# A change to a kernel

A Trainium2 kernel in Tile for eight cores. Each change is traced through the code before it is run; then its result is given, and at the end why.

## The inputs

From the reference program:

~~~python
kernel_name = 'mk_decoder_preln_d1_seqx_r4_11f102'
~~~

The reference program's inputs, by name, type and shape, before any split over the cores:

~~~text
x: bfloat16 [32, 256, 256]
ctx_1024: bfloat16 [32, 256, 256]
L0_attn_ln1_w: bfloat16 [256]
L0_attn_ln1_b: bfloat16 [256]
L0_attn_ln2_w: bfloat16 [256]
L0_attn_ln2_b: bfloat16 [256]
L0_attn_att_tmk: bfloat16 [1, 1, 256]
L0_attn_att_tmv: bfloat16 [1, 1, 256]
L0_attn_att_tmr: bfloat16 [1, 1, 256]
L0_attn_time_decay: bfloat16 [256]
L0_attn_time_first: bfloat16 [256]
L0_attn_Wk: bfloat16 [256, 256]
L0_attn_Wv: bfloat16 [256, 256]
L0_attn_Wr: bfloat16 [256, 256]
L0_attn_Wo: bfloat16 [256, 256]
L0_attn_ffn_tmk: bfloat16 [1, 1, 256]
L0_attn_ffn_tmr: bfloat16 [1, 1, 256]
L0_attn_Wkey: bfloat16 [1024, 256]
L0_attn_Wrec: bfloat16 [256, 256]
L0_attn_Wval: bfloat16 [256, 1024]
L0_ffn_U1: bfloat16 [256, 64]
L0_ffn_V1: bfloat16 [64, 1024]
L0_ffn_b1: bfloat16 [1024]
L0_ffn_U2: bfloat16 [1024, 64]
L0_ffn_V2: bfloat16 [64, 256]
L0_ffn_b2: bfloat16 [256]
~~~

## The kernel

This version passes the check below.

~~~python
import numpy as np
import concourse.bass as bass
from concourse import mybir
from concourse.masks import make_identity
F = mybir.ActivationFunctionType
A = mybir.AluOpType
X = mybir.AxisListType.X
BF = mybir.dt.bfloat16
FP = mybir.dt.float32
EPS = 1e-5
P = 128
NS = 4
T = 256
SKEW = 4
C = 256
CORES = ("core_a", "core_b", "hbm")
def input_shard_spec():
    return {"x": (CORES, None, None), "ctx_1024": (CORES, None, None)}
def _tables():
    p = np.arange(P)
    r = p // 16
    mask = np.zeros((1, 512), np.float32)
    mp = np.zeros((P, 7, 256), np.float32)
    for L in range(1, 8):
        mask[0, (8 + L) * 8:(8 + L) * 8 + L] = -1e18
        mask[0, 128 + L * 8:128 + L * 8 + 8 - L] = -1e18
        for c in range(P):
            mp[c, L - 1, 128 + c if c // 16 >= L else (8 - L) * 16 + c] = 1.0
    mask[0, 256:448] = mask[0, 0:192]
    e8 = np.zeros((P, 8), np.float32)
    e8[p, r] = 1.0
    return mask, mp.reshape(P, -1), e8
def kernel(tc, ins, outs):
    nc = tc.nc
    V, G, S, PE = nc.vector, nc.gpsimd, nc.scalar, nc.tensor
    lp = nc.allow_low_precision(reason="bf16 activations, fp32 accumulation")
    lp.__enter__()
    I = {k.replace("L0_attn_", "a_").replace("L0_ffn_", "f_"): v for k, v in ins.items()}
    x, ctx = I["x"], I["ctx_1024"]
    out = outs[0]
    from contextlib import ExitStack
    es = ExitStack()
    with es:
        cp = es.enter_context(tc.sbuf_pool(name="const", bufs=1))
        wk = es.enter_context(tc.sbuf_pool(name="work", bufs=2))
        pmm = es.enter_context(tc.psum_pool(name="pmm", bufs=1))
        turn = [0]
        def prep_tag():
            turn[0] = (turn[0] + 1) % 4
            return ("wk2", "wk3", "res2", "res3")[turn[0]]
        dr = es.enter_context(tc.tile_pool(name="dr", bufs=2, space=bass.MemoryType.DRAM))
        ident = cp.tile([P, P], BF, name="ident")
        make_identity(nc, ident[:])
        wn = {}
        def load_w(nm):
            R, K = I[nm].shape
            if R * K > 65536:
                t = wk.tile([P, R // P, K], BF, name="n_" + nm, tag="pw")
            else:
                t = cp.tile([P, R // P, K], BF, name="n_" + nm)
            nc.sync.dma_start(out=t[:], in_=I[nm].rearrange("(o p) k -> p o k", p=P))
            wn[nm] = t
        xts = []
        def load_x(s):
            xt = cp.tile([P, 2, C], BF, name=f"xt{s}")
            nc.sync.dma_start(out=xt[:], in_=x[s].rearrange("(i p) c -> p i c", p=P))
            xts.append(xt)
        rows = cp.tile([32, P], BF, name="rows")
        vec = {}
        nrow = 0
        load_x(0)
        for nm in ("a_Wk", "a_Wv", "a_Wr"):
            load_w(nm)
        for k, nm in enumerate(("a_ln1_w", "a_ln1_b", "a_ln2_w", "a_ln2_b", "a_att_tmk", "a_att_tmv", "a_att_tmr",
                                "a_ffn_tmk", "a_ffn_tmr", "a_time_decay", "a_time_first", "f_b1")):
            ap = I[nm]
            if len(ap.shape) == 3:
                ap = ap[0, 0]
            n = ap.shape[0] // P
            (nc.scalar if k % 2 else G).dma_start(out=rows[nrow:nrow + n, :], in_=ap.rearrange("(h p) -> h p", p=P))
            vec[nm] = (nrow, n)
            nrow += n
        for s in range(1, NS):
            load_x(s)
        load_w("a_Wo")
        cts = cp.tile([P, NS * 2, C], BF, name="cts")
        for s in range(NS):
            nc.scalar.dma_start(out=cts[:, 2 * s:2 * s + 2, :], in_=ctx[s].rearrange("(i p) c -> p i c", p=P))
        for nm in ("a_Wkey", "a_Wrec", "a_Wval"):
            load_w(nm)
        mask_d, mp_d, e8_d = (nc.inline_tensor(t, name=f"tbl{k}") for k, t in enumerate(_tables()))
        maskt = cp.tile([1, 512], BF, name="maskt")
        G.dma_start(maskt[:], mask_d[:])
        e8 = cp.tile([P, 8], BF, name="e8")
        G.dma_start(e8[:], e8_d[:])
        mpt = cp.tile([P, 7, 256], BF, name="mpt")
        G.dma_start(mpt[:], mp_d[:].rearrange("p (a b) -> p a b", a=7))
        u1 = cp.tile([P, 2, 64], BF, name="u1")
        nc.sync.dma_start(out=u1[:], in_=I["f_U1"].rearrange("(o p) k -> p o k", p=P))
        v1 = cp.tile([64, 1024], BF, name="v1")
        nc.sync.dma_start(out=v1[:], in_=I["f_V1"][:, :])
        u2 = cp.tile([P, 8, 64], BF, name="u2")
        nc.sync.dma_start(out=u2[:], in_=I["f_U2"].rearrange("(o p) k -> p o k", p=P))
        v2 = cp.tile([65, C], BF, name="v2")
        nc.sync.dma_start(out=v2[0:64, :], in_=I["f_V2"][:, :])
        nc.sync.dma_start(out=v2[64:65, :], in_=I["f_b2"].rearrange("(o p) -> o p", o=1))
        ones = cp.tile([1, P], BF, name="ones")
        V.memset(ones[:], 1.0)
        neghalf = cp.tile([P, 4], FP, name="neghalf")
        V.memset(neghalf[:], -0.5)
        pv = pmm.tile([P, 32], BF, name="pv", tag=prep_tag())
        PE.transpose(pv[:, :nrow], rows[:nrow, :], ident[:nrow, :nrow])
        vecs = cp.tile([P, 32], FP, name="vecs")
        V.tensor_copy(vecs[:, :nrow], pv[:, :nrow])
        def vc(nm, h):
            a, n = vec[nm]
            return vecs[:, a + h:a + h + 1]
        om = cp.tile([P, 5, 2], FP, name="om")
        a0 = vec["a_att_tmk"][0]
        V.tensor_scalar(om[:].rearrange("p a b -> p (a b)"), vecs[:, a0:a0 + 10], -1.0, 1.0, A.mult, A.add)
        wdec = cp.tile([P, 2], FP, name="wdec")
        a0 = vec["a_time_decay"][0]
        S.activation(wdec[:], vecs[:, a0:a0 + 2], F.Exp)
        V.tensor_scalar(wdec[:], wdec[:], -1.0, None, A.mult)
        uh = cp.tile([P, 2], FP, name="uh")
        a0 = vec["a_time_first"][0]
        V.tensor_scalar(uh[:], vecs[:, a0:a0 + 2], 0.5, None, A.mult)
        def wtrans(nm, c):
            t = wn[nm]
            R = t.shape[1]
            for o0 in range(0, R, 4):
                n = min(4, R - o0)
                ps = pmm.tile([P, 512], BF, name="wtp", tag=prep_tag())
                for o in range(n):
                    PE.transpose(ps[:, o * P:(o + 1) * P], t[:, o0 + o, c * P:(c + 1) * P], ident[:])
                yield o0 * P, ps, n * P
        W = {}
        def wpair(nm, mixi, mixname):
            R = wn[nm].shape[1] * P
            wa = cp.tile([P, 2, R], BF, name="wa_" + nm)
            wb = cp.tile([P, 2, R], BF, name="wb_" + nm)
            W[nm] = (wa, wb)
            for c in range(2):
                for c0, ps, n in wtrans(nm, c):
                    V.tensor_scalar(wa[:, c, c0:c0 + n], ps[:, :n], vc(mixname, c), None, A.mult)
                    S.activation(wb[:, c, c0:c0 + n], ps[:, :n], F.Copy, scale=om[:, mixi, c:c + 1])
                    yield
        def wsingle(nm, K, scale):
            wa = cp.tile([P, K // P, wn[nm].shape[1] * P], BF, name="wt_" + nm)
            W[nm] = wa
            for c in range(K // P):
                for c0, ps, n in wtrans(nm, c):
                    S.activation(wa[:, c, c0:c0 + n], ps[:, :n], F.Copy, scale=scale)
                    yield
        ct = cp.tile([P, 16, NS * T], BF, name="ct")
        def cprep():
            for s in range(NS):
                for h in range(2):
                    ps = pmm.tile([P, 512], BF, name="ctp", tag=prep_tag())
                    for i in range(2):
                        PE.transpose(ps[:, i * P:(i + 1) * P], cts[:, 2 * s + i, h * P:(h + 1) * P], ident[:])
                    S.activation(ct[:, 8 - h, s * T:(s + 1) * T], ps[:, :T], F.Copy)
                if s % 2 == 1:
                    cs = slice((s - 1) * T, (s + 1) * T)
                    for j in range(1, 8):
                        nc.sync.dma_start(out=ct[0:P - 16 * j, j - 1, cs], in_=ct[16 * j:P, 8, cs])
                        nc.sync.dma_start(out=ct[P - 16 * j:P, j - 1, cs], in_=ct[0:16 * j, 7, cs])
                    for L in range(1, 8):
                        nc.sync.dma_start(out=ct[0:16 * L, 8 + L, cs], in_=ct[0:16 * L, 8, cs])
                        nc.sync.dma_start(out=ct[16 * L:P, 8 + L, cs], in_=ct[0:P - 16 * L, 8, cs])
                yield
        def prep():
            yield from cprep()
            yield from wsingle("a_Wo", 256, 0.5)
            yield from wpair("a_Wrec", 4, "a_ffn_tmr")
            yield from wpair("a_Wkey", 3, "a_ffn_tmk")
            yield from wsingle("a_Wval", 1024, 0.5)
        for nm, mixi, mixname in (("a_Wk", 0, "a_att_tmk"), ("a_Wv", 1, "a_att_tmv"), ("a_Wr", 2, "a_att_tmr")):
            for _ in wpair(nm, mixi, mixname):
                pass
        def stats(src, nm):
            st = wk.tile([P, 2, 6], FP, name="st_" + nm)
            mv = wk.tile([P, 2, 2], FP, name="mv_" + nm)
            for i in range(2):
                V.bn_stats(st[:, i, :], src[:, i, :])
            for i in range(2):
                V.bn_aggr(mv[:, i, :], st[:, i, :])
            return mv
        def normed(src, mv, nm):
            rs = wk.tile([P, 2, 2], FP, name="rs_" + nm)
            mr = wk.tile([P, 2], FP, name="mr_" + nm)
            G.tensor_scalar(rs[:, 0, :], mv[:, :, 1], EPS, None, A.add)
            G.tensor_scalar(mr[:], mv[:, :, 0], -1.0, None, A.mult)
            G.tensor_tensor(rs[:, 0, :], rs[:, 0, :], neghalf[:, :2], A.pow)
            G.tensor_tensor(rs[:, 1, :], mr[:], rs[:, 0, :], A.mult)
            n = wk.tile([P, 2, C], BF, name="n_" + nm)
            for i in range(2):
                S.activation(n[:, i, :], src[:, i, :], F.Identity, bias=rs[:, 1, i:i + 1], scale=rs[:, 0, i:i + 1])
            return n
        def feat_major(n, nm, s):
            ps = pmm.tile([P, 2, T], BF, name="tp_" + nm, tag=f"wk{s}")
            for h in range(2):
                for i in range(2):
                    PE.transpose(ps[:, h, i * P:(i + 1) * P], n[:, i, h * P:(h + 1) * P], ident[:])
            return ps
        def chain(s):
            xt = xts[s]
            mv = stats(xt, "1")
            rs = wk.tile([P, 2, 2], FP, name="rs1")
            V.tensor_scalar(rs[:, 0, :], mv[:, :, 1], EPS, None, A.add)
            V.tensor_scalar(rs[:, 1, :], mv[:, :, 1], 1.0 + EPS, EPS * EPS, A.mult, A.add)
            yield
            G.tensor_tensor(rs[:].rearrange("p a b -> p (a b)"), rs[:].rearrange("p a b -> p (a b)"), neghalf[:, :4], A.pow)
            yield
            nmr = wk.tile([P, 2], FP, name="nmr")
            V.scalar_tensor_tensor(nmr[:], mv[:, :, 0], -1.0, rs[:, 0, :], A.mult, A.mult)
            nmr1 = wk.tile([P, 2], FP, name="nmr1")
            V.scalar_tensor_tensor(nmr1[:], mv[:, :, 0], -1.0, rs[:, 1, :], A.mult, A.mult)
            n0 = wk.tile([P, 2, C], BF, name="n0")
            n1 = wk.tile([P, 2, C], BF, name="n1")
            for i in range(2):
                S.activation(n1[:, i, :], xt[:, i, :], F.Identity, bias=nmr1[:, i:i + 1], scale=rs[:, 1, i:i + 1])
            yield
            ps = feat_major(n1, "1", s)
            h1 = wk.tile([P, 2, T + 2], BF, name="h1")
            for h in range(2):
                G.memset(h1[:, h, 0:2], 0.0)
                S.activation(h1[:, h, 2:], ps[:, h, :], F.Identity, bias=vc("a_ln1_b", h), scale=vc("a_ln1_w", h))
            def mixmm(ps, wab, hb, m0, N=P):
                for c in range(2):
                    PE.matmul(ps, lhsT=wab[0][:, c, m0:m0 + N], rhs=hb[:, c, 2:], start=c == 0, stop=False)
                    PE.matmul(ps, lhsT=wab[1][:, c, m0:m0 + N], rhs=hb[:, c, 1:T + 1], start=False, stop=c == 1)
            yield
            pk = pmm.tile([P, 2, T], FP, name="pk", tag=f"wk{s}")
            for m in range(2):
                mixmm(pk[:, m, :], W["a_Wk"], h1, m * P)
            ks = wk.tile([P, 2, T], FP, name="ks")
            S.activation(ks[:], pk[:], F.Copy)
            yield
            pvv = pmm.tile([P, 2, T], FP, name="pvv", tag=f"res{s}")
            for m in range(2):
                mixmm(pvv[:, m, :], W["a_Wv"], h1, m * P)
            vs = wk.tile([P, 2, T], BF, name="vs")
            S.activation(vs[:], pvv[:], F.Copy)
            pr = pmm.tile([P, 2, T], FP, name="pr", tag=f"wk{s}")
            for m in range(2):
                mixmm(pr[:, m, :], W["a_Wr"], h1, m * P)
            thr = wk.tile([P, 2, T], BF, name="thr")
            S.activation(thr[:], pr[:], F.Tanh, scale=0.5)
            yield
            pp = wk.tile([P, 2, T + 1], FP, name="pp")
            G.memset(pp[:, :, 0:1], -1e38)
            for h in range(2):
                V.tensor_tensor_scan(pp[:, h, 1:], wdec[:, h:h + 1].to_broadcast([P, T]), ks[:, h, :], -1e38, A.add, A.max)
            yield
            z1 = wk.tile([P, 2, T], BF, name="z1")
            z2 = wk.tile([P, 2, T], BF, name="z2")
            z3 = wk.tile([P, 2, T], BF, name="z3")
            G.tensor_tensor(z1[:], pp[:, :, 0:T], pp[:, :, 1:], A.subtract)
            G.tensor_tensor(z2[:], ks[:], pp[:, :, 1:], A.subtract)
            G.tensor_tensor(z3[:], ks[:], pp[:, :, 0:T], A.subtract)
            yield
            e1, th, e2 = z1, z3, z2
            for h in range(2):
                S.activation(e1[:, h, :], z1[:, h, :], F.Exp, bias=wdec[:, h:h + 1])
                S.activation(th[:, h, :], z3[:, h, :], F.Tanh, bias=uh[:, h:h + 1], scale=0.5)
            S.activation(e2[:], z2[:], F.Exp)
            e2v = wk.tile([P, 2, T], BF, name="e2v")
            V.tensor_tensor(e2v[:], e2[:], vs[:], A.mult)
            yield
            ab = wk.tile([P, 2, 2, T + 2], BF, name="ab")
            G.memset(ab[:, :, :, 0:1], 0.0)
            for h in range(2):
                V.tensor_tensor_scan(ab[:, 0, h, 1:T + 1], e1[:, h, :], e2v[:, h, :], 0.0, A.mult, A.add)
                V.tensor_tensor_scan(ab[:, 1, h, 1:T + 1], e1[:, h, :], e2[:, h, :], 0.0, A.mult, A.add)
            yield
            s1 = wk.tile([P, 2, T], BF, name="s1")
            sv = wk.tile([P, 2, 2, T], BF, name="sv")
            V.tensor_scalar(s1[:], th[:], -0.5, 0.5, A.mult, A.add)
            V.tensor_scalar(sv[:, 1], th[:], 0.5, 0.5, A.mult, A.add)
            V.tensor_tensor(sv[:, 0], sv[:, 1], vs[:], A.mult)
            nd = wk.tile([P, 2, 2, T], BF, name="nd")
            for k in range(2):
                V.tensor_tensor(nd[:, k], ab[:, k, :, 0:T], s1[:], A.mult)
            V.tensor_tensor(nd[:], nd[:], sv[:], A.add)
            yield
            rd = wk.tile([P, 2, T], BF, name="rd")
            V.reciprocal(rd[:], nd[:, 1])
            V.tensor_scalar(thr[:], thr[:], 1.0, None, A.add)
            yy = wk.tile([P, 2, T], BF, name="yy")
            V.tensor_tensor(yy[:], nd[:, 0], thr[:], A.mult)
            V.tensor_tensor(yy[:], yy[:], rd[:], A.mult)
            yield
            for i in range(2):
                S.activation(n0[:, i, :], xt[:, i, :], F.Identity, bias=nmr[:, i:i + 1], scale=rs[:, 0, i:i + 1])
            res = pmm.tile([P, 2, C], FP, name="res", tag=f"res{s}")
            for i in range(2):
                for c in range(2):
                    PE.matmul(res[:, i, :], lhsT=yy[:, c, i * P:(i + 1) * P], rhs=W["a_Wo"][:, c, :], start=i + c == 0, stop=False, skip_group_check=True)
            PE.matmul(res[:], lhsT=ident[:], rhs=n0[:], start=False, stop=True, skip_group_check=True)
            yield
            mv = stats(res, "2")
            n2 = normed(res, mv, "2")
            yield
            ps = feat_major(n2, "2", s)
            h2 = wk.tile([P, 2, T + 2], BF, name="h2")
            for h in range(2):
                G.memset(h2[:, h, 0:2], 0.0)
                S.activation(h2[:, h, 2:], ps[:, h, :], F.Identity, bias=vc("a_ln2_b", h), scale=vc("a_ln2_w", h))
            yield
            prec = pmm.tile([P, 2, C], FP, name="prec", tag=f"wk{s}")
            for i in range(2):
                for c in range(2):
                    PE.matmul(prec[:, i, :], lhsT=h2[:, c, 2 + i * P:2 + (i + 1) * P], rhs=W["a_Wrec"][0][:, c, :], start=c == 0, stop=False)
                    PE.matmul(prec[:, i, :], lhsT=h2[:, c, 1 + i * P:1 + (i + 1) * P], rhs=W["a_Wrec"][1][:, c, :], start=False, stop=c == 1)
            thc = wk.tile([P, 2, C], BF, name="thc")
            S.activation(thc[:], prec[:], F.Tanh, scale=0.5)
            yield
            kk = wk.tile([P, 8, T], BF, name="kk", tag="kk", bufs=3)
            for g in range(4):
                yield
                pkk = pmm.tile([P, 2, T], FP, name="pkk", tag=f"wk{s}")
                for m in range(2):
                    mixmm(pkk[:, m, :], W["a_Wkey"], h2, (2 * g + m) * P)
                S.activation(kk[:, 2 * g:2 * g + 2, :], pkk[:], F.Relu)
                if g % 2:
                    S.activation(kk[:, 2 * g:2 * g + 2, :], kk[:, 2 * g:2 * g + 2, :], F.Square)
                else:
                    V.tensor_tensor(kk[:, 2 * g:2 * g + 2, :], kk[:, 2 * g:2 * g + 2, :], kk[:, 2 * g:2 * g + 2, :], A.mult)
            yield
            pkv = pmm.tile([P, 2, C], FP, name="pkv", tag=f"wk{s}")
            for i in range(2):
                for c in range(8):
                    PE.matmul(pkv[:, i, :], lhsT=kk[:, c, i * P:(i + 1) * P], rhs=W["a_Wval"][:, c, :], start=c == 0, stop=c == 7)
            yield
            gk = wk.tile([P, 2, C], BF, name="gk")
            V.scalar_tensor_tensor(gk[:], thc[:], 1.0, pkv[:], A.add, A.mult)
            PE.matmul(res[:], lhsT=ident[:], rhs=xt[:], start=False, stop=False, skip_group_check=True)
            PE.matmul(res[:], lhsT=ident[:], rhs=gk[:], start=False, stop=True, skip_group_check=True)
            yield
            mv = stats(res, "3")
            n3 = normed(res, mv, "3")
            yield
            ps = feat_major(n3, "3", s)
            qT = wk.tile([P, 2, T], BF, name="qT")
            V.tensor_copy(qT[:], ps[:])
            cseq = ct[:, :, s * T:(s + 1) * T]
            yield
            prod = wk.tile([P, 24, T], BF, name="prod", tag="big")
            for a in range(0, 16, 4):
                V.tensor_tensor(prod[:, a:a + 4, :], cseq[:, a:a + 4, :], qT[:, 1:2, :].to_broadcast([P, 4, T]), A.mult)
            for a in range(0, 8, 4):
                V.tensor_tensor(prod[:, 16 + a:20 + a, :], cseq[:, 8 + a:12 + a, :], qT[:, 0:1, :].to_broadcast([P, 4, T]), A.mult)
            yield
            sc = pmm.tile([P, 2, 256], FP, name="sc", tag=f"wk{s}")
            PE.matmul(sc[:], lhsT=ones[:], rhs=maskt[:], start=True, stop=True)
            for i in range(2):
                for jj in range(24):
                    k = jj if jj <= 16 else 40 - jj
                    PE.matmul(sc[:, i, k * 8:k * 8 + 8], lhsT=prod[:, jj, i * P:(i + 1) * P], rhs=e8[:], start=False, stop=jj == 23, skip_group_check=True)
            yield
            nm = wk.tile([P, 2, 16], BF, name="nm")
            V.tensor_reduce(nm[:, :, 0:8], sc[:, :, 0:128].rearrange("p i (j r) -> p i r j", r=8), axis=X, op=A.max, negate=True)
            V.tensor_reduce(nm[:, :, 8:16], sc[:, :, 128:192].rearrange("p i (j r) -> p i r j", r=8), axis=X, op=A.max, negate=True)
            for i in range(2):
                PE.matmul(sc[:, i, 0:128], lhsT=ident[:], rhs=nm[:, i:i + 1, 0:8].to_broadcast([P, 16, 8]), start=False, stop=False, skip_group_check=True)
                PE.matmul(sc[:, i, 128:192], lhsT=ident[:], rhs=nm[:, i:i + 1, 8:16].to_broadcast([P, 8, 8]), start=False, stop=True, skip_group_check=True)
            yield
            pe = wk.tile([P, 2, 192], BF, name="pe")
            S.activation(pe[:], sc[:, :, 0:192], F.Exp, scale=0.25)
            yield
            sm = wk.tile([P, 2, 16], FP, name="sm")
            V.tensor_reduce(sm[:, :, 0:8], pe[:, :, 0:128].rearrange("p i (j r) -> p i r j", r=8), axis=X, op=A.add)
            V.tensor_reduce(sm[:, :, 8:16], pe[:, :, 128:192].rearrange("p i (j r) -> p i r j", r=8), axis=X, op=A.add)
            rsm = wk.tile([P, 2, 16], BF, name="rsm")
            V.reciprocal(rsm[:], sm[:])
            V.tensor_tensor(pe[:, :, 0:128].rearrange("p i (j r) -> p i j r", r=8), pe[:, :, 0:128].rearrange("p i (j r) -> p i j r", r=8),
                            rsm[:, :, 0:8].unsqueeze(2).to_broadcast([P, 2, 16, 8]), A.mult)
            V.tensor_tensor(pe[:, :, 128:192].rearrange("p i (j r) -> p i j r", r=8), pe[:, :, 128:192].rearrange("p i (j r) -> p i j r", r=8),
                            rsm[:, :, 8:16].unsqueeze(2).to_broadcast([P, 2, 8, 8]), A.mult)
            pem = pe[:, :, 72:128].rearrange("p i (l r) -> p i l r", r=8)[:, :, :, 0:7]
            V.tensor_tensor(pem, pem, pe[:, :, 143:192].rearrange("p i (l r) -> p i l r", r=7), A.add)
            yield
            pt = pmm.tile([P, 2, T], BF, name="pt", tag=f"wk{s}")
            for i in range(2):
                PE.transpose(pt[:, 0, i * P:(i + 1) * P], pe[:, i, 0:128], ident[:])
                PE.transpose(pt[0:8, 1, i * P:(i + 1) * P], pe[:, i, 128:136], ident[:])
            pu = wk.tile([P, 2, T], BF, name="pu")
            V.tensor_copy(pu[:, 0, :], pt[:, 0, :])
            S.activation(pu[0:8, 1, :], pt[0:8, 1, :], F.Copy)
            du = dr.tile([8, 17, T], BF, name="du")
            nc.sync.dma_start(out=du[:, 0:16, :].rearrange("r t k -> t r k"), in_=pu[:, 0, :])
            nc.sync.dma_start(out=du[:, 16, :], in_=pu[0:8, 1, :])
            yield
            pw = wk.tile([P, 17, T], BF, name="pw", tag="pw")
            for a, b in ((0, 8), (8, 17)):
                nc.sync.dma_start(out=pw[:, a:b, :], in_=du[:, a:b, :].unsqueeze(1).to_broadcast([8, 16, b - a, T]))
            yield
            V.tensor_tensor(pw[:, 0:8, :], pw[:, 0:8, :], cseq[:, 0:8, :], A.mult)
            V.tensor_tensor(pw[:, 8:16, :], pw[:, 8:16, :], cseq[:, 8:16, :], A.mult)
            V.tensor_tensor(pw[:, 16, :], pw[:, 16, :], cseq[:, 8, :], A.mult)
            for i in range(2):
                ts = slice(i * P, (i + 1) * P)
                for t in range(9):
                    PE.matmul(res[:, i, P:2 * P], lhsT=pw[:, t, ts], rhs=ident[:], start=False, stop=False, skip_group_check=True)
                PE.matmul(res[:, i, 0:P], lhsT=pw[:, 16, ts], rhs=ident[:], start=False, stop=False, skip_group_check=True)
                for L in range(1, 8):
                    c0 = 16 * (8 - L)
                    PE.matmul(res[:, i, c0:], lhsT=pw[:, 8 + L, ts], rhs=mpt[:, L - 1, c0:], start=False, stop=L == 7, skip_group_check=True)
            yield
            mv = stats(res, "4")
            n4 = normed(res, mv, "4")
            yield
            ps = feat_major(n4, "4", s)
            nT = wk.tile([P, 2, T], BF, name="nT")
            V.tensor_copy(nT[:], ps[:])
            yield
            pp1 = pmm.tile([P, 2, T], FP, name="pp1", tag=f"wk{s}")
            for c in range(2):
                PE.matmul(pp1[0:64, 0, :], lhsT=u1[:, c, :], rhs=nT[:, c, :], start=c == 0, stop=c == 1)
            p1 = wk.tile([64, T], BF, name="p1")
            S.activation(p1[:], pp1[0:64, 0, :], F.Copy)
            yield
            hh = wk.tile([P, 8, T], BF, name="hh", tag="kk", bufs=3)
            for g in range(4):
                yield
                ph = pmm.tile([P, 2, T], FP, name="ph", tag=f"wk{s}")
                for m in range(2):
                    f = 2 * g + m
                    PE.matmul(ph[:, m, :], lhsT=v1[:, f * P:(f + 1) * P], rhs=p1[:], start=True, stop=True)
                for m in range(2):
                    f = 2 * g + m
                    S.activation(hh[:, f, :], ph[:, m, :], F.Gelu_apprx_tanh, bias=vc("f_b1", f))
            yield
            pq = pmm.tile([P, 2, T], FP, name="pq", tag=f"wk{s}")
            for c in range(8):
                PE.matmul(pq[0:64, 0, :], lhsT=u2[:, c, :], rhs=hh[:, c, :], start=c == 0, stop=c == 7)
            q1 = wk.tile([65, T], BF, name="q1")
            G.memset(q1[64:65, :], 1.0)
            S.activation(q1[0:64, :], pq[0:64, 0, :], F.Copy)
            for i in range(2):
                PE.matmul(res[:, i, :], lhsT=q1[:, i * P:(i + 1) * P], rhs=v2[:], start=False, stop=True, skip_group_check=True)
            yield
            ot = wk.tile([P, 2, C], BF, name="ot")
            S.activation(ot[:], res[:], F.Copy)
            yield
            inc = cc.remote_dma_broadcast_einops(evs[s][:], ot[:].rearrange("p i c -> p (i c)"), remote_sem=cc.sems[s], repeat="R p f -> S R p f")
            yield
            yield
            cc.wait_inc(cc.sems[s], inc, acquire=[evs[s][:]])
            for rk in range(8):
                nc.sync.dma_start(out=out[rk * NS + s].rearrange("(i p) c -> p i c", p=P),
                                  in_=evs[s][rk].rearrange("p (i c) -> p i c", i=2))
        evs = [dr.tile([8, P, 2 * C], BF, name=f"ev{s}", bufs=1) for s in range(NS)]
        cc = es.enter_context(tc.collective(replica_groups=[list(range(8))], shared_outs=[e[:] for e in evs], sems=NS))
        live, t = [prep()], 0
        while live or t <= SKEW * (NS - 1):
            if t % SKEW == 0 and t // SKEW < NS:
                live.append(chain(t // SKEW))
            live = [g for g in live if next(g, live) is not live]
            t += 1
~~~

## The check

Each version is built for the chip and then run in the instruction-level simulator with its race detector on. The run must end, and the outputs must be finite and agree with the reference within bounds. A version can fail by a data race, a semaphore race, a deadlock, NaN or inf, wrong values, a read of memory that it has not written, or a refusal by the build. The simulator fills memory that was never written with NaN and refuses most reads of bytes that still belong to an earlier tile. Tile gives a tile its slot at its first write; tiles of one tag take their slots in the order in which the code first writes them, while other ready work may be reordered; a deadlock over slots is found when the kernel is built.

## Change 1, to the kernel above

~~~diff
--- before.py
+++ after.py
@@ -11,7 +11,7 @@
 P = 128
 NS = 4
 T = 256
-SKEW = 4
+SKEW = 2
 C = 256
 CORES = ("core_a", "core_b", "hbm")
 def input_shard_spec():
~~~

### Trace

1. The diff has one hunk: `SKEW = 4` becomes `SKEW = 2`. It is read in `while live or t <= SKEW * (NS - 1)` and `if t % SKEW == 0 and t // SKEW < NS`. It alters the trip at which chains 1, 2 and 3 start (4, 8, 12 become 2, 4, 6), and so the code order of first writes on the PSUM tags `wk2`, `wk3`, `res2` and `res3`. No shape, index or semaphore count changes.

2. Segments of a chain, counted by its yields: 3 `feat_major` 1; 4 `pk`; 5 `pvv` and `pr`; 12 `res`; 14 `feat_major` 2; 15 `prec`; 17 to 20 `pkk`; 21 `pkv`; 22 `gk` and its matmuls into `res`; 25 `prod`; 31 `pw`; 42 `ot`. Chain s runs segment k at trip SKEW*s + k. `prep()` stands first in `live`, so it runs first in each trip.

3. Steps of `prep()`: `cprep` takes trips 0 to 3, with two PSUM tiles each. `a_Wo` has R=2 blocks and K=256, giving trips 4 and 5. `a_Wrec` takes 6 and 7. `a_Wkey` has eight row blocks, two chunks for each of two c, giving 8 to 11. `a_Wval` has K=1024, one chunk for each of eight c, giving 12 to 19.

4. Are weights written in code before any chain reads them? Chain 0 is the earliest reader and its start is unmoved: `a_Wo` at trip 12, `a_Wrec` at 15, `a_Wkey` at 17, `a_Wval` at 21, `ct` at 25. All lie after the trips in step 3, so every read follows its writer.

5. The work tags: does a two-slot tag reverse its order? Each chain goes through the same segments and chain s stays ahead of chain s+1, so a tag used once per chain is first written in the order 0, 1, 2, 3. Chain 2 waits only for an earlier chain to release. For `kk`, `kk3` is created at about trip 23 and `hh0` at 37; `hh0` waits for a `kk` whose release is that chain's `pkv`, which needs no `hh`. Tag `pw` is held by `n_a_Wkey` and `n_a_Wval`, whose last readers in `prep()` come before `pw` of chain 0 in code at trip 31. No cycle arises from the work tags themselves.

6. The PSUM tags: `prep_tag()` hands out `wk2`, `wk3`, `res2`, `res3`, shared with chains 2 and 3, and `pmm` has `bufs=1`. Does `prep()` still ask for `res2` after chain 2 has opened its long-lived `res`? The rotation by hand: `pv` sets turn 1, six weight chunks bring it to 7 mod 4 = 3, and eight `cprep` tiles leave it at 3. Trip 4 therefore gets index 0, `wk2`. Then 5 `wk3`, 6 `res2`, 7 `res3`, repeating every four trips: 16 `wk2`, 17 `wk3`, 18 `res2`, 19 `res3`.

7. Chain 2 now starts at trip 4. Its `pvv` takes `res2` at trip 9 and is released by the `vs` copy, so `prep()` at 10 and 14 can follow. Its `res` takes `res2` at 4+12 = 16. The last reader of that tile is `S.activation(ot[:], res[:], F.Copy)`, segment 42, trip 46. With the old skew `res` came at trip 20, after the last `prep()` tile.

8. At trip 18 `prep()` writes `wtp` with tag `res2`, for `a_Wval` c=6. Code order puts it behind `res` of chain 2, so its transposes wait for that `res` to be released. The release needs `ot`, which needs `PE.matmul(res[:], lhsT=ident[:], rhs=gk[:], ...)`; `gk` reads `pkv`; `pkv` reads `rhs=W["a_Wval"][:, c, :]` for c = 0..7, including c=6. That slice is written only from the waiting `wtp`. The circle closes.

9. Could reordering escape it? First writes of one tag keep code order, and the single slot leaves no alternative. The same happens on `res3`: chain 3 starts at 6 and opens `res` at 18, while `prep()` wants `res3` at 19 for c=7, needed by the same `pkv`.

10. The short tiles on `wk2` and `wk3` (chain 2 at trips 7, 8, 9, 18; `prep()` at 8, 12, 16) are each emptied by an evacuation without later weights, so they pass.

11. Ranking: the `res2` cycle is certain on every schedule and met while building, before any value can be compared; the `res3` cycle is a second instance. The forecast is a deadlock over slots found by the build.

Verdict before the run: it deadlocks (chance of passing: 3 in 100).

### Result

The version deadlocked.

~~~text
concourse.bass_interp.DeadlockException: Deadlock detected!
Tile q1_2054 (needed by I-2055, InstMemset from kernel.py::439) is waiting for a slot of tag 'q1' (without tag= or offset=, a tile's tag is its name) of pool 'work' (bufs=2); all of that tag's slots are held by q1_1965, q1_2008.
Tile wtp_907 (needed by I-908, InstMatmult from kernel.py::135) is waiting for a slot of tag 'res2' of pool 'pmm' (bufs=1); all of that tag's slots are held by res_845.
Tile wtp_941 (needed by I-942, InstMatmult from kernel.py::135) is waiting for a slot of tag 'res3' of pool 'pmm' (bufs=1); all of that tag's slots are held by res_935.
Tile pkk_1054 (needed by I-1055, InstMatmult from kernel.py::231) is waiting for a slot of tag 'wk2' of pool 'pmm' (bufs=1); all of that tag's slots are held by prec_967.
Tile thc_976 (needed by I-977, InstActivation from kernel.py::317) is waiting for a slot of tag 'thc' (without tag= or offset=, a tile's tag is its name) of pool 'work' (bufs=2); all of that tag's slots are held by thc_799, thc_884.
Tile pkk_1146 (needed by I-1147, InstMatmult from kernel.py::231) is waiting for a slot of tag 'wk3' of pool 'pmm' (bufs=1); all of that tag's slots are held by prec_1065.
If the tiles on a line above must be live at the same time, raise bufs= for their tag or give some of them another tag.
Core 0, ins I-909, InstMatmult from kernel.py::135 deadlocked waiting for instruction I-908, InstMatmult from kernel.py::135 to start in instruction I-909
Core 0, ins I-910, InstActivation from kernel.py::153 deadlocked waiting for instruction I-908, InstMatmult from kernel.py::135 to complete in instruction I-910
Core 0, ins I-910, InstActivation from kernel.py::153 deadlocked waiting for instruction I-909, InstMatmult from kernel.py::135 to complete in instruction I-910
Core 0, ins I-943, InstMatmult from kernel.py::135 deadlocked waiting for instruction I-942, InstMatmult from kernel.py::135 to start in instruction I-943
[cut]
~~~

## Trying a fix

Step 8 found this fault: wtp_907, the c=6 chunk, waits for `res2` behind res_845. Step 9's second instance is wtp_941 behind res_935 on `res3`. A repair must keep preparation off both long-lived tags; `prep_tag()` hands them out, so the rotation keeps only `wk2` and `wk3`.

~~~diff
--- before.py
+++ after.py
@@ -47,6 +47,6 @@
         turn = [0]
         def prep_tag():
-            turn[0] = (turn[0] + 1) % 4
-            return ("wk2", "wk3", "res2", "res3")[turn[0]]
+            turn[0] = (turn[0] + 1) % 2
+            return ("wk2", "wk3")[turn[0]]
         dr = es.enter_context(tc.tile_pool(name="dr", bufs=2, space=bass.MemoryType.DRAM))
         ident = cp.tile([P, P], BF, name="ident")
~~~

Trips 18 and 19 now take `wk2` and `wk3`. At trip 18 `prep()` runs before chain 2's second `feat_major`; chain 3's comes at 20. Earlier tiles there are emptied into `h1`, `ks` and `thr`, whose older holders need no late weight. No space is added. The risk is a hidden slot cycle or an ordering fault under the closer chains; the work tags keep chain order, so passing is likely. Chance of passing: 86 in 100.

The patched version passed the check.

The run confirms that the slot rings are gone and that no other fault stops this version in the check; it was not run on a chip. The patch cures the fault and keeps `SKEW = 2`. It gives up rotation over four banks: a preparation chunk now waits for the chunk two before it, or for a chain tile between them. Another place to mend would be `prep()`, advanced twice a trip to finish before trip 16; that was not run. So the sentence before the run that a repair must keep preparation off both long-lived tags is too strict: it is enough that `prep()` makes its last request on each tag before that tag's `res`.

## Why change 1 failed

The deciding rule, stated with the check, is that Tile gives a slot at first write, and that tiles of one tag are first written in code order. With one slot, a later tile therefore waits for the full life of the earlier one. That is fatal where the earlier tile's release needs the later tile's data.

Before the change, chains 2 and 3 opened `res` at trips 20 and 24, after the last `prep()` tile at 19. That order alone protected the same lines.

On a chip. The build stops while the instructions are being ordered, so no program exists and nothing reaches a chip.

The trace in hindsight. Steps 7 and 8 decided it, and step 9's second ring on `res3` is borne out as well. Recounting segments, `prep()` trips and the tag rotation confirms their numbers.

Step 10's "are each emptied by an evacuation without later weights, so they pass" holds for the trips it lists, but the list stops at 18. Chain 2's `prec` takes `wk2` at trip 19; its evacuation needs a `thc` slot, held by `thc_799` and `thc_884`, which wait for `pkv`. So `prec_967` holds `wk2`, as a consequence of the ring.

In the patched version `prep()` makes its last request for `wk2` at trip 18, before that `prec`, so the late tile cannot block it.

To carry over. When a change moves the start of interleaved generators that share one-slot tags, list the first writes of each tag by trip. Check that no tile takes the slot before a producer whose output that tile's own release needs, whether directly or through a wait for another tag's slot.
